# A change to a kernel

A Trainium2 kernel in Tile. Each change is traced through the code before it is run; then its result is given, and at the end why.

## The inputs

From the reference program:

~~~python
kernel_name = 'mk_decoder_preln_d2_seqx_r4_2c236e'
~~~

The reference program's inputs, by name, type and shape:

~~~text
x: float32 [2, 1024, 256]
ctx_768: float32 [2, 64, 192]
mask_BxS2_bk0: bool [2, 64]
L0_attn_ln1_g: float32 [256]
L0_attn_ln1_b: float32 [256]
L0_attn_wq: float32 [256, 256]
L0_attn_wk: float32 [256, 256]
L0_attn_wv: float32 [256, 256]
L0_attn_wo: float32 [256, 256]
L0_attn_bo: float32 [256]
L0_attn_ln2_g: float32 [256]
L0_attn_ln2_b: float32 [256]
L0_attn_w_ff1: float32 [256, 1024]
L0_attn_b_ff1: float32 [1024]
L0_attn_w_ff2: float32 [1024, 256]
L0_attn_b_ff2: float32 [256]
L0_attn_w_d: float32 [256, 256]
L0_attn_b_d: float32 [256]
L0_xattn_ln_x_g: float32 [192]
L0_xattn_ln_x_b: float32 [192]
L0_xattn_ln_l_g: float32 [256]
L0_xattn_ln_l_b: float32 [256]
L0_xattn_qn_g: float32 [64]
L0_xattn_kn_g: float32 [64]
L0_xattn_Wq: float32 [256, 256]
L0_xattn_Wkv: float32 [512, 192]
L0_xattn_Wlkv: float32 [512, 256]
L0_xattn_Wo: float32 [256, 256]
L0_xattn_bo: float32 [256]
L0_ffn_wf: float32 [256, 256]
L0_ffn_uf: float32 [256, 256]
L0_ffn_bf: float32 [256]
L0_ffn_wi: float32 [256, 256]
L0_ffn_ui: float32 [256, 256]
L0_ffn_bi: float32 [256]
L0_ffn_wc: float32 [256, 256]
L0_ffn_uc: float32 [256, 256]
L0_ffn_bc: float32 [256]
L0_ffn_wo: float32 [256, 256]
L0_ffn_uo: float32 [256, 256]
L0_ffn_bo: float32 [256]
L0_ffn_in_c: float32 [256]
L1_attn_Wqkv: float32 [16, 256, 48]
L1_attn_bqkv: float32 [16, 48]
L1_attn_Wout: float32 [256, 256]
L1_attn_bout: float32 [256]
L1_xattn_wq: float32 [256, 256]
L1_xattn_bq: float32 [256]
L1_xattn_wk: float32 [192, 256]
L1_xattn_bk: float32 [256]
L1_xattn_wv: float32 [192, 256]
L1_xattn_bv: float32 [256]
L1_xattn_wo: float32 [256, 256]
L1_xattn_bo: float32 [256]
L1_ffn_router_w: float32 [256, 8]
L1_ffn_w0_kernel: float32 [8, 256, 1368]
L1_ffn_w1_kernel: float32 [8, 256, 1368]
L1_ffn_wo_kernel: float32 [8, 1368, 256]
~~~

## The kernel

This version passes the check below. Parts that the changes do not touch are left out, as marked.

~~~python
from contextlib import ExitStack, contextmanager
from itertools import chain, zip_longest
import concourse.bass as bass
import concourse.tile as tile
from concourse import mybir
from concourse.masks import make_identity
from concourse._compat import with_exitstack
F32 = mybir.dt.float32
BF16 = mybir.dt.bfloat16
U8 = mybir.dt.uint8
AF = mybir.ActivationFunctionType
ALU = mybir.AluOpType
AX = mybir.AxisListType
P = 128
B, N, D = 2, 1024, 256
NT = B * N // P
TB = N // P
DC = D // P
CTX, CK, CP = 64, 192, 96
FF = 1024
EPS = 1e-5
NEG = -1e30
G, E, C, SG = 8, 8, 64, 256
# ... lines 24 to 37 left out
    plan, at = {}, 0
# ... lines 39 to 52 left out
        for name, (at, ch, cols) in plan.items()
    }
def drain(steps):
    for _ in steps:
        pass
class Core:
# ... lines 59 to 70 left out
    def t(self):
        return self.ps.tile([P, 512], F32, tag="t", bufs=self.count["t"], name="ps_t")
    def o(self):
        return self.ps.tile([P, 512], F32, tag="o", bufs=self.count["o"], name="ps_o")
    def small(self, shape, tag, bufs=4):
        return self.tiny.tile(shape, F32, tag=tag, bufs=bufs, name=tag)
    def evac(self, out, in_):
# ... lines 78 to 80 left out
        else:
            self.nc.scalar.copy(out, in_)
    def vec(self, name, i=0, parts=P):
        at = VEC[name][0] + i
        return self.vecs[:parts, at : at + 1]
    def affine(self, out, in_, scale, bias, kc):
        if kc % 2 == 0:
            self.nc.vector.tensor_scalar(out, in_, scale, bias, ALU.mult, ALU.add)
        else:
            self.nc.scalar.activation(out, in_, AF.Identity, bias=bias, scale=scale)
    def rsqrt(self, v, n, parts=P):
        nc = self.nc
        if n <= 8:
            y = self.small([P, n], f"rs_y{n}")
            nc.gpsimd.tensor_tensor(y[:parts], v, self.minus_half[:parts, :n], ALU.pow)
            return y
        sd = self.small([P, n], f"rs_sd{n}")
        y = self.small([P, n], f"rs_y{n}")
        t = self.small([P, n], f"rs_t{n}")
        nc.scalar.activation(sd[:parts], v, AF.Sqrt)
        nc.vector.reciprocal(y[:parts], sd[:parts])
        nc.vector.tensor_mul(t[:parts], y[:parts], y[:parts])
        nc.vector.tensor_mul(t[:parts], t[:parts], v)
        nc.vector.tensor_scalar(t[:parts], t[:parts], -0.5, 1.5, ALU.mult, ALU.add)
        nc.vector.tensor_mul(y[:parts], y[:parts], t[:parts])
        return y
    def ln_stats(self, rows, n, twice=False, parts=P):
        nc = self.nc
        st = self.small([P, n, 6], f"ln_st{n}")
        mv = self.small([P, n, 2], f"ln_mv{n}")
        for i in range(n):
            nc.vector.bn_stats(st[:parts, i, :], rows(i))
        for i in range(n):
            nc.vector.bn_aggr(mv[:parts, i, :], st[:parts, i, :])
        ve = self.small([P, n], f"ln_ve{n}")
        nc.vector.tensor_scalar_add(ve[:parts], mv[:parts, :, 1], EPS)
        r = self.rsqrt(ve[:parts], n, parts)
        if not twice:
            return mv, r
        u = self.small([P, n], f"ln_u{n}")
        nc.vector.tensor_mul(u[:parts], r[:parts], r[:parts])
        nc.vector.tensor_mul(u[:parts], u[:parts], mv[:parts, :, 1])
        nc.vector.tensor_scalar_add(u[:parts], u[:parts], EPS)
        r2 = self.rsqrt(u[:parts], n, parts)
        rr = self.small([P, n], f"ln_rr{n}")
        nc.vector.tensor_mul(rr[:parts], r2[:parts], r[:parts])
        return mv, r, rr
    def ln_apply(self, out, in_, mv, r, i):
        self.nc.vector.tensor_scalar(
            out, in_, mv[:, i, 0:1], r[:, i : i + 1], ALU.subtract, ALU.mult
        )
    def feature_major(self, rows, dst, put=None):
        for kc in range(DC):
            tb = self.t()
            for i in range(4):
                self.nc.tensor.transpose(tb[:, i * P : (i + 1) * P], rows(i)[:, kc * P : (kc + 1) * P], self.ident)
            if put is None:
                self.evac(dst[:, kc, :], tb)
            else:
                put(dst[:, kc, :], tb, kc)
# ... lines 141 to 143 left out
    def add_row(self, four, name):
        self.nc.gpsimd.tensor_tensor(four, four, self.row(name).unsqueeze(1).to_broadcast([P, 4, D]), ALU.add)
# ... lines 146 to 150 left out
def norm_rows(k, pool, x, g, twice=False, bufs=2):
    rows = lambda i: x[:, 4 * g + i, :]
    got = k.ln_stats(rows, 4, twice)
    r = got[-1]
    xh = pool.tile([P, 4, D], F32, tag="xh", bufs=bufs, name="xh")
    for i in range(4):
        k.ln_apply(xh[:, i, :], rows(i), got[0], r, i)
    return xh
class Linear:
# ... lines 160 to 169 left out
    def turned(self, rows, out, put):
        k = self.k
        for kc in range(DC):
            tb = k.t()
            for i in range(4):
                k.nc.tensor.transpose(tb[:, i * P : (i + 1) * P], rows[:, i, kc * P : (kc + 1) * P], k.ident)
            put(out[:, kc, :], tb, kc)
    def norm(self, b, half):
# ... lines 178 to 182 left out
        mv, r, rr = k.ln_stats(rows, 4, twice=True)
        xh = self.rows4("xh").rearrange("p (t d) -> p t d", d=D)
        for i in range(4):
            k.ln_apply(xh[:, i, :], rows(i), mv, rr, i)
        self.turned(
            xh, self.hT[b][:, :, half * 512 : (half + 1) * 512],
            lambda out, in_, kc: k.affine(out, in_, k.vec("ln1_g", kc), k.vec("ln1_b", kc), kc),
        )
        for i in range(4):
            k.ln_apply(self.h0[:, 4 * g + i, :], rows(i), mv, r, i)
    def keys(self, b):
        k, nc, w = self.k, self.k.nc, self.w
        scale = 64.0 ** -0.25
        hT = self.hT[b]
        kT = self.kT[b] = self.long("kT")
        for mc in range(DC):
# ... lines 199 to 208 left out
            m = k.small([P, 1], "k_m")
            nc.vector.tensor_reduce(m, s, AX.X, ALU.max, negate=True)
            nc.vector.tensor_scalar_mul(m, m, scale)
            nc.scalar.activation(
                kT[:, mc, :], s, AF.Exp, bias=m, scale=scale, accum_out=self.ksum[:, b, mc : mc + 1]
            )
        nc.vector.reciprocal(self.ksum[:, b, :], self.ksum[:, b, :])
# ... lines 216 to 229 left out
    def values(self, b):
        vr = self.vr[b] = self.own.tile([P, TB, D], F32, tag="vr", bufs=2, name="vr")
        for g in range(2):
            s = self.rows_of(b, g, "wv")
            self.k.nc.scalar.copy(vr[:, 4 * g : 4 * g + 4, :].rearrange("p t d -> p (t d)"), s)
    def queries(self, b):
        k, nc = self.k, self.k.nc
        scale = 64.0 ** -0.25
        qT = self.qT[b] = self.long("qT")
        for g in range(2):
# ... lines 240 to 242 left out
            m, sm = k.small([P, 16], "q_m"), k.small([P, 16], "q_s")
            nc.vector.tensor_reduce(m, s, AX.X, ALU.max)
            nc.vector.tensor_tensor(q3, s, m.unsqueeze(2).to_broadcast([P, 16, 64]), ALU.subtract)
            nc.scalar.activation(qe, qe, AF.Exp, scale=scale)
            nc.vector.tensor_reduce(sm, q3, AX.X, ALU.add)
            nc.vector.reciprocal(sm, sm)
            nc.vector.tensor_tensor(q3, q3, sm.unsqueeze(2).to_broadcast([P, 16, 64]), ALU.mult)
# ... lines 250 to 253 left out
    def context(self, b):
# ... lines 255 to 257 left out
        for at in range(0, TB, 4):
# ... lines 259 to 269 left out
        for pr in range(DC):
            for i in range(TB):
                nc.tensor.matmul(
                    t[:, pr * P : (pr + 1) * P],
                    lhsT=vr[:, i, pr * P : (pr + 1) * P],
                    rhs=krs[i // 4][:, i % 4, pr * P : (pr + 1) * P],
                    start=(i == 0),
                    stop=(i == TB - 1),
                )
        for hh in range(2):
            sl = slice(hh * 64, hh * 64 + 64)
            nc.vector.tensor_copy(c[sl, :, sl], t[sl, : DC * P].rearrange("p (r d) -> p r d", r=DC)[:, :, sl])
        t = k.t()
        for pr in range(DC):
            nc.tensor.matmul(
                t[:, pr * D : (pr + 1) * D], lhsT=c[:, pr, :], rhs=w["wo"][:, pr, :], start=True, stop=True
            )
        wc = self.wc[b] = self.own.tile([P, DC, D], F32, tag=f"wc{b}", bufs=1, name=f"wc{b}")
        sums = self.ksum[:, b, :]
        nc.vector.scalar_tensor_tensor(
            wc[:64, 0, :], t[:64, :D], sums[:64, 0:1], k.row("bo")[:64], ALU.mult, ALU.add
        )
        nc.vector.tensor_scalar_mul(wc[64:, 0, :], t[64:, :D], sums[64:, 0:1])
        nc.vector.tensor_scalar_mul(wc[:, 1, :], t[:, D:], sums[:, 1:2])
    def attend(self, b):
        k, nc = self.k, self.k.nc
        for g in range(2):
            s = k.s()
            for i in range(4):
                at = (4 * g + i) * P
                for pr in range(DC):
                    nc.tensor.matmul(
                        s[:, i * D : (i + 1) * D],
                        lhsT=self.qT[b][:, pr, at : at + P],
                        rhs=self.wc[b][:, pr, :],
                        start=(pr == 0),
                        stop=(pr == DC - 1),
# ... lines 307 to 309 left out
    def front(self, g):
# ... lines 311 to 313 left out
        mv, r = k.ln_stats(rows, 4)
        xh = self.four("xh").rearrange("p (t d) -> p t d", d=D)
        for i in range(4):
            k.ln_apply(xh[:, i, :], rows(i), mv, r, i)
        hT = self.ffT[g] = self.four("hT2").rearrange("p (c n) -> p c n", c=DC)
        self.turned(
            xh, hT, lambda out, in_, kc: k.affine(out, in_, k.vec("ln2_g", kc), k.vec("ln2_b", kc), kc)
        )
    def back(self, g):
# ... lines 323 to 336 left out
        for f2 in range(4):
            fT = self.pool.tile([P, 2, 512], F32, tag="fT", bufs=4, name="fT")
            for i in range(2):
                tb = k.t()
                fc = 2 * f2 + i
                for kc in range(DC):
                    nc.tensor.matmul(
                        tb,
# ... lines 345 to 349 left out
                nc.scalar.activation(fT[:, i, :], tb, AF.Gelu_apprx_tanh, bias=k.vec("b_ff1", fc))
# ... lines 351 to 364 left out
        oT = self.four("oT").rearrange("p (c n) -> p c n", c=DC)
        for dc in range(DC):
            nc.scalar.activation(
                oT[:, dc, :], out[:, dc * 512 : (dc + 1) * 512], AF.Identity, bias=k.vec("b_ff2", dc)
# ... lines 369 to 371 left out
        nc.vector.tensor_tensor(four, four, k.row("b_d").unsqueeze(1).to_broadcast([P, 4, D]), ALU.add)
        s = k.f()
        for i in range(4):
            for c in range(DC):
                nc.tensor.matmul(
                    s[:, i * D : (i + 1) * D],
                    lhsT=oT[:, c, i * P : (i + 1) * P],
# ... lines 379 to 384 left out
    def attention(self, own):
# ... lines 386 to 407 left out
        drain(self.back(0))
        self.attend(1)
    def rest(self):
        drain(self.back(1))
        for g in range(2, 4):
            self.front(g)
class Latent:
# ... lines 415 to 417 left out
    def __init__(self, k, x, wt, pool):
# ... lines 419 to 422 left out
        self.pair1 = tile("pair1", [P, P])
        self.pair1h = tile("pair1h", [P, P], BF16)
        self.ones_h = tile("ones_h", [P, P], BF16)
        self.ident_h = tile("ident_h", [P, P], BF16)
        nc.gpsimd.memset(self.pair1, 0.0)
        for hh in range(2):
            sl = slice(hh * 64, hh * 64 + 64)
            nc.gpsimd.memset(self.pair1[sl, sl], 1.0)
        nc.gpsimd.tensor_copy(self.pair1h, self.pair1)
        nc.gpsimd.memset(self.ones_h, 1.0)
        nc.gpsimd.tensor_copy(self.ident_h, k.ident)
        self.parts = []
        for i in range(2):
# ... lines 436 to 446 stand in the diff
        cr = tile("cr", [P, CK])
        nc.sync.dma_start(out=cr, in_=ctx)
        m8 = tile("m8", [P, B * CTX], U8)
        nc.sync.dma_start(out=m8, in_=mask[0].partition_broadcast(P))
        self.mrow = tile("mrow", [P, B, CTX])
        nc.vector.tensor_copy(self.mrow.rearrange("p b n -> p (b n)"), m8)
        nc.vector.tensor_scalar(self.mrow, self.mrow, 1.0, -NEG, ALU.subtract, ALU.mult)
        c8 = tile("c8", [P, B], U8)
        for hh in range(2):
            for b in range(B):
                nc.sync.dma_start(
                    out=c8[hh * 64 : hh * 64 + 64, b : b + 1],
# ... lines 459 to 462 left out
        nc.vector.tensor_scalar(self.mcol, self.mcol, 1.0, -NEG, ALU.subtract, ALU.mult)
# ... lines 464 to 467 left out
        mv, r = k.ln_stats(lambda i: cr, 1)
        nc.vector.tensor_scalar(cr, cr, mv[:, 0, 0:1], r[:, 0:1], ALU.subtract, ALU.mult)
        yield
        tb = k.t()
        for kc in range(2):
            nc.tensor.transpose(tb[:CP, kc * P : (kc + 1) * P], cr[:, kc * CP : (kc + 1) * CP], k.ident)
        xcT = tile("xcT", [CP, 2, B, 2, CTX])
        for kc in range(2):
            for d in range(2):
                k.affine(
                    xcT[:, kc, :, d, :],
                    tb[:CP, kc * P : (kc + 1) * P].rearrange("p (b n) -> p b n", b=B),
# ... lines 480 to 482 left out
        for b in range(B):
            tb = k.t()
            for kc in range(2):
                nc.tensor.matmul(
                    tb,
# ... lines 488 to 493 left out
            sq = pool.tile([P, D], F32, tag="cksq", bufs=2, name="cksq")
            nc.scalar.copy(kt, tb[:, :D])
            for hh in range(2):
                sl = slice(hh * 64, hh * 64 + 64)
                nc.vector.tensor_copy(
                    self.vbd[sl, b, :, hh, :],
                    tb[sl, D:].rearrange("p (r h d) -> p r h d", h=2, d=64)[:, :, hh, :],
                )
            yield
            nc.vector.tensor_mul(sq, kt, kt)
            ss = k.small([P, 4], "ss4")
            nc.vector.tensor_reduce(ss, sq.rearrange("p (h d) -> p h d", d=64), AX.X, ALU.add)
            nc.vector.tensor_scalar(ss, ss, 1.0 / 64, 1e-16, ALU.mult, ALU.max)
            ri = k.rsqrt(ss, 4)
            k3 = kt.rearrange("p (h d) -> p h d", d=64)
            nc.vector.tensor_tensor(k3, k3, ri.unsqueeze(2).to_broadcast([P, 4, 64]), ALU.mult)
            tb = k.t()
            for pr in range(2):
                nc.tensor.transpose(tb[:, pr * P : (pr + 1) * P], kt[:, pr * P : (pr + 1) * P], k.ident)
            for hh in range(2):
                sl = slice(hh * 64, hh * 64 + 64)
                nc.vector.tensor_scalar_mul(
                    self.kbd[sl, b, :, hh, :],
                    tb[sl, : 2 * P].rearrange("p (r d n) -> p r d n", r=2, d=2)[:, :, hh, :],
                    self.gk[sl],
                )
            yield
# ... lines 521 to 528 stand in the diff
                for i in range(4):
                    at = (kc * 4 + i) * P
                    nc.tensor.transpose(s[:, at : at + P], xh[:, i, kc * P : (kc + 1) * P], k.ident)
            for kc in range(DC):
                k.affine(
# ... lines 534 to 542 stand in the diff
                for kc in range(DC):
                    nc.tensor.matmul(
                        s[:, i * 512 : (i + 1) * 512],
                        lhsT=lnT[:, kc, (t + i) * P : (t + i + 1) * P],
                        rhs=w["qk"][:, kc, :],
                        start=(kc == 0),
                        stop=(kc == DC - 1),
                    )
# ... lines 551 to 558 stand in the diff
        vr = self.vr[b] = keep.tile([P, TB, D], F32, tag="vr", bufs=1, name="vr")
        for t in range(0, TB, 4):
            s = k.s()
            for i in range(4):
                for kc in range(DC):
                    nc.tensor.matmul(
                        s[:, i * D : (i + 1) * D],
                        lhsT=lnT[:, kc, (t + i) * P : (t + i + 1) * P],
                        rhs=w["v"][:, kc, :],
                        start=(kc == 0),
                        stop=(kc == DC - 1),
# ... lines 570 to 577 stand in the diff
                q3, q3, ri[:, t * 8 : (t + 4) * 8].unsqueeze(2).to_broadcast([P, 32, 64]), ALU.mult
            )
            yield
        for pr in range(2):
            u = 2 * b + pr
            for tiles, name, at, g in ((self.q, "qT", 0, self.gq), (self.kt, "kT", D, self.gk)):
                dst = tiles[u] = keep.tile([P, N], F32, tag=name, bufs=2, name=name)
                s = k.s()
                for t in range(TB):
                    nc.tensor.transpose(
                        s[:, t * P : (t + 1) * P], qk[:, t, at + pr * P : at + (pr + 1) * P], k.ident
                    )
                nc.scalar.activation(dst, s, AF.Copy, scale=g)
                if pr:
# ... lines 592 to 594 left out
    def maxima(self, u):
        k, nc, pool = self.k, self.k.nc, self.late
        b, pr = divmod(u, 2)
        q, kt = self.q[u], self.kt[u]
        part = pool.tile([P, 3, TB, 2], F32, tag="part", bufs=2, name="part")
        for j in range(2):
            s = k.s()
            for i in range(4):
                nc.tensor.matmul(
                    s[:, i * P : (i + 1) * P],
                    lhsT=q[:, (4 * j + i) * P : (4 * j + i + 1) * P],
                    rhs=self.kbd[:, b, pr].rearrange("p h n -> p (h n)"),
                    start=(i == 0),
                    stop=(i == 3),
                    skip_group_check=True,
                )
            s3 = s[:, :512].rearrange("p (g n) -> p g n", n=CTX)
            nc.vector.tensor_tensor(
                s3, s3, self.mrow[:, b].unsqueeze(1).to_broadcast([P, 8, CTX]), ALU.add
            )
            nc.vector.tensor_reduce(
                part[:, 2, 4 * j : 4 * j + 4, :].rearrange("p t h -> p (t h)"), s3, AX.X, ALU.max, negate=True
            )
            yield
        for qt in range(TB):
            for half in range(2):
                s = k.s()
                s3 = s.rearrange("p (h n) -> p h n", h=2)
                for hh in range(2):
                    rows = slice(hh * 64, hh * 64 + 64)
# ... lines 625 to 631 left out
                nc.vector.tensor_reduce(part[:, half, qt, :], s3, AX.X, ALU.max, negate=True)
                yield
        m = pool.tile([P, TB, 2], F32, tag="m", bufs=2, name="m")
        nc.vector.tensor_tensor(m, part[:, 0], part[:, 1], ALU.min)
        nc.vector.tensor_tensor(m, m, part[:, 2], ALU.min)
# ... lines 637 to 641 left out
    def augment(self, u):
        k, nc, pool = self.k, self.k.nc, self.late
        tb = k.t().bitcast(BF16)
        mp = self.parts[u % 2].rearrange("p t h c -> p t (h c)")
        for t in range(TB):
            nc.tensor.transpose(tb[:, t * P : (t + 1) * P], mp[:, t, :], self.ident_h)
        rows = self.rows[u] = pool.tile([P, N], BF16, tag="mrows", bufs=2, name="mrows")
        nc.vector.tensor_copy(rows, tb)
    def product(self):
        k, nc, pool = self.k, self.k.nc, self.late
        u, j, kk, first, last, pT, acc = self.waiting.pop(0)
        b, pr = divmod(u, 2)
        if first:
            self.o = k.o()
        if kk < TB:
            for hh in range(2):
                h = 2 * pr + hh
                nc.tensor.matmul(
                    self.o[hh * 64 : hh * 64 + 64, :],
                    lhsT=self.vr[b][:, kk, h * 64 : (h + 1) * 64],
                    rhs=pT[:, hh, :],
                    start=first,
                    stop=last,
                    skip_group_check=True,
                )
        else:
            nc.tensor.matmul(
                self.o, lhsT=self.vbd[:, b, pr].rearrange("p h d -> p (h d)"), rhs=pT[:, 0, :],
                start=first, stop=last, skip_group_check=True,
            )
            self.text_pT = pT
# ... lines 673 to 689 stand in the diff
        q, kt, rows = self.q[u], self.kt[u], self.rows[u]
        for j in range(2):
            cols = slice(j * 512, (j + 1) * 512)
            acc = pool.tile([P, 2, 512], F32, tag="acc", bufs=2, name="acc")
            for n, kk in enumerate([TB] + list(range(TB))):
                s = k.s()
                pT = pool.tile([P, 2, 512], F32, tag="pT", bufs=5, name="pT")
                if kk == TB:
                    nc.tensor.matmul(
                        s[:, :512], lhsT=self.kbd[:, b, pr].rearrange("p h n -> p (h n)"), rhs=q[:, cols],
                        start=True, stop=False,
                    )
                    nc.tensor.matmul(s[:, :512], lhsT=self.pair1h, rhs=rows[:, cols], start=False, stop=True)
                    nc.scalar.activation(pT[:, 0, :], s[:, :512], AF.Exp, bias=self.mcol[:, b : b + 1])
                else:
                    s3 = s.rearrange("p (h n) -> p h n", h=2)
                    for i in range(2):
                        for hh in range(2):
                            hr = slice(hh * 64, hh * 64 + 64)
                            nc.tensor.matmul(
                                s3[:, hh, :],
                                lhsT=self.ones_h[hr, :] if i else kt[hr, kk * P : (kk + 1) * P],
                                rhs=rows[hr, cols] if i else q[hr, cols],
                                start=(i == 0),
                                stop=(i == 1),
                            )
                    nc.scalar.activation(pT, s3, AF.Exp)
                    if n == 1:
                        before = pT
# ... lines 719 to 724 stand in the diff
                yield
    def finish(self, b):
        k, nc, x = self.k, self.k.nc, self.x
        for j in range(2):
            s = k.s()
            for i in range(4):
                for c in range(DC):
                    nc.tensor.matmul(
                        s[:, i * D : (i + 1) * D],
                        lhsT=self.oT[(b, j)][:, c, i * P : (i + 1) * P],
                        rhs=self.w["wo"][:, c, :],
                        start=(c == 0),
                        stop=(c == DC - 1),
                    )
            four = x[:, b * TB + 4 * j : b * TB + 4 * j + 4, :]
            nc.vector.tensor_tensor(four, four, s.rearrange("p (t d) -> p t d", t=4), ALU.add)
            yield
    def start(self, ctx, mask):
        text, prepare = self.text(ctx, mask), self.prepare(0)
        next(text)
# ... lines 745 to 747 left out
    def run(self, late):
        def drain(steps):
            for _ in steps:
                pass
        self.late, self.oT = late, {}
# ... lines 753 to 755 left out
        def max_step():
# ... lines 757 to 762 left out
            next(ahead)
            made += 1
            if i == n - 1:
                drain(ahead)
# ... lines 767 to 774 left out
        for u in range(units):
# ... lines 776 to 778 left out
            for i in range(n):
                if u == 2 and i == 4:
                    side = self.finish(0)
                if u != 0 or i < n - self.LEAD:
                    max_step()
                next(attend)
                next(side, None)
                if u + 1 < units and i == n - self.LEAD + 2:
                    self.augment(u + 1)
            drain(attend)
            if u == 0:
                drain(side)
                for _ in range(self.LEAD):
                    max_step()
# ... lines 793 to 799 stand in the diff
    with tc.tile_pool(name="cell", bufs=1) as pool:
        k.tiny = pool
        xT = pool.tile([P, DC, B * N], F32, tag="xT", bufs=1, name="xT")
        for g in range(NT // 4):
            xh = norm_rows(k, pool, x, g)
            k.feature_major(lambda i: xh[:, i, :], xT[:, :, g * 512 : (g + 1) * 512])
        gb = pool.tile([P, 3, DC], F32, tag="gb", bufs=1, name="gb")
        for gi, (u, bias) in enumerate((("uf", "bf"), ("ui", "bi"), ("uc", "bc"))):
            for mc in range(DC):
                o = k.o()
                for kc in range(DC):
                    nc.tensor.matmul(
# ... lines 812 to 817 left out
                nc.vector.tensor_add(gb[:, gi, mc : mc + 1], o[:, 0:1], k.vec(bias, mc))
        state = None
        for step in range(2):
            new = pool.tile([P, DC, N], F32, tag="state", bufs=2, name="state")
            for nb in range(2):
                cols = slice(nb * 512, (nb + 1) * 512)
                for mc in range(DC):
# ... lines 825 to 827 left out
                    for gi, (wn, un, bias) in enumerate((("wf", "uf", "bf"), ("wi", "ui", "bi"), ("wc", "uc", "bc"))):
# ... lines 829 to 840 left out
                        nc.scalar.activation(
                            gt, outs[gi], AF.Tanh if gi == 2 else AF.Sigmoid,
                            bias=k.vec(bias, mc) if step else gb[:, gi, mc : mc + 1],
# ... lines 844 to 850 left out
                    else:
                        nc.vector.scalar_tensor_tensor(
                            new[:, mc, cols], f, k.vec("in_c", mc), i, ALU.mult, ALU.add
                        )
            state = new
        for t in range(NT):
            rows = slice((t % TB) * P, (t % TB + 1) * P)
# ... lines 858 to 866 left out
class Causal:
# ... lines 868 to 870 left out
    def __init__(self, k, x, wt, pool):
# ... lines 872 to 876 left out
        at = VEC["sq_b"][0]
# ... lines 878 to 880 left out
        for i in range(2):
            m = pool.tile([P, TB, 4, 32], F32, tag=f"mneg{i}", bufs=1, name=f"mneg{i}")
# ... lines 883 to 888 left out
    def prepare(self, b):
        k, nc, pool, x = self.k, self.k.nc, self.pool, self.x
        xT = self.xT[b] = pool.tile([P, DC, N], F32, tag="xT", bufs=2, name="xT")
        vr = self.vr[b] = pool.tile([P, TB, 16, 32], F32, tag="vr", bufs=2, name="vr")
        nc.gpsimd.memset(vr, 0.0)
        nc.gpsimd.memset(vr[:, :, :, AUG], 1.0)
        for g in range(2):
            xh = norm_rows(k, pool, x, 2 * b + g, bufs=1)
# ... lines 897 to 899 left out
            for kc in range(DC):
                for i in range(4):
                    at = (kc * 4 + i) * P
                    nc.tensor.transpose(s[:, at : at + P], xh[:, i, kc * P : (kc + 1) * P], k.ident)
            nc.scalar.copy(xT[:, :, g * 512 : (g + 1) * 512], s.rearrange("p (c n) -> p c n", c=DC))
            yield
        for t in range(0, TB, 4):
# ... lines 907 to 916 left out
            nc.vector.tensor_tensor(
                vr[:, t : t + 4, :, :16],
                s.rearrange("p (t h d) -> p t h d", t=4, d=16),
                self.bv.rearrange("p (h d) -> p h d", d=16).unsqueeze(1).to_broadcast([P, 4, 16, 16]),
                ALU.add,
            )
            yield
    def project(self, u):
        k, nc, pool = self.k, self.k.nc, self.pool
        b, grp = divmod(u, 4)
        for name, tiles, bias, scale in (
            ("k", self.kt, k.vec("sk_b", grp), 1.0),
            ("q", self.q, self.qb[:, grp : grp + 1], 0.25),
        ):
# ... lines 931 to 941 left out
            nc.scalar.activation(dst, s, AF.Identity, bias=bias, scale=scale)
            yield
    def plan(self):
        b = []
        for j in range(2):
            for kk in list(range(4 * j, 4 * j + 4)) + list(range(4 * j)):
                b += [(j, kk, pr, max(0, kk * P - j * 512)) for pr in (1, 0)]
        left = [(qt, half, pr) for qt in range(TB) for half in range(qt // 4 + 1) for pr in range(2)]
        wide = lambda qt, half: min(512, (qt + 1) * P - half * 512)
        a = [None] * len(b)
        for i, (_, _, pr, q0) in enumerate(b):
            pick = next(e for e in left if wide(*e[:2]) == 512 - q0 and e[2] != pr)
# ... lines 954 to 956 left out
    def maxima(self, u):
        k, nc, pool = self.k, self.k.nc, self.pool
        q, kt, m = self.q[u], self.kt[u], self.mneg[u % 2]
        part = pool.tile([P, 2, 4, 4], F32, tag="part", bufs=2, name="part")
        for qt, half, pr, n in self.a:
# ... lines 962 to 964 left out
            for hh in range(2):
                rows = slice((2 * pr + hh) * 32, (2 * pr + hh) * 32 + 32)
# ... lines 967 to 973 left out
            if at + n == (qt + 1) * P:
                nc.vector.tensor_tensor(
                    s3[:, :, n - P : n],
                    s3[:, :, n - P : n],
                    k.causal.unsqueeze(1).to_broadcast([P, 2, P]),
                    ALU.add,
                )
            two = slice(2 * pr, 2 * pr + 2)
            out = m[:, qt, two, AUG] if qt < 4 else part[:, half, qt - 4, two]
            nc.vector.tensor_reduce(out, s3[:, :, :n], AX.X, ALU.max, negate=True)
            yield
        nc.vector.tensor_tensor(m[:, 4:, :, AUG], part[:, 0], part[:, 1], ALU.min)
    def augment(self, u):
# ... lines 987 to 989 left out
        for t in range(TB):
            nc.tensor.transpose(s[:, t * P : (t + 1) * P], m[:, t, :], k.ident)
        nc.vector.tensor_tensor(self.q[u], self.q[u], s, ALU.add)
    def product(self):
# ... lines 994 to 998 left out
        cols = slice(q0, 512) if first else slice(mid, 512) if self.half else slice(q0, mid)
        for hh in range(4):
            nc.tensor.matmul(
# ... lines 1002 to 1006 left out
                skip_group_check=True,
# ... lines 1008 to 1012 left out
        if last:
            nc.scalar.copy(oS[:, grp, j * 512 : (j + 1) * 512], self.o)
    def attend(self, u):
# ... lines 1016 to 1021 left out
        for j, kk, pr, q0 in self.b:
            if pr:
                pts = {}
            pT = pts[pr] = pool.tile([P, 2, 512], F32, tag="pT", bufs=7, name="pT")
            heads = []
            for hh in range(2):
                rows = slice((2 * pr + hh) * 32, (2 * pr + hh) * 32 + 32)
# ... lines 1029 to 1039 left out
            if kk >= 4 * j:
                nc.gpsimd.affine_select(
                    out=pT[:, :, q0 : q0 + P], in_=pT[:, :, q0 : q0 + P], compare_op=ALU.is_ge,
                    fill=0.0, base=0, pattern=[[0, 2], [1, P]], channel_multiplier=-1,
# ... lines 1044 to 1046 left out
            if pr == 0:
# ... lines 1048 to 1050 left out
    def finish(self, b):
        k, nc, pool, x = self.k, self.k.nc, self.pool, self.x
        oS = self.oS[b]
        for t in range(0, TB, 2):
            s = k.s()
            for i in range(2):
                for grp in range(4):
                    at = i * 512 + grp * P
                    nc.tensor.transpose(s[:, at : at + P], oS[:, grp, (t + i) * P : (t + i + 1) * P], k.ident)
            s3 = s.rearrange("p (t h d) -> p t h d", t=2, d=32)
            rd = k.small([P, 2, 16], "rd")
            nc.vector.reciprocal(rd, s3[:, :, :, AUG])
            y = pool.tile([P, 2, D], F32, tag="y", bufs=1, name="y")
            nc.vector.tensor_tensor(
                y.rearrange("p t (h d) -> p t h d", d=16),
                s3[:, :, :, :16],
                rd.unsqueeze(3).to_broadcast([P, 2, 16, 16]),
                ALU.mult,
            )
            yield
            s = k.s()
            for c in range(DC):
                for i in range(2):
                    at = (c * 2 + i) * P
                    nc.tensor.transpose(s[:, at : at + P], y[:, i, c * P : (c + 1) * P], k.ident)
            yT = pool.tile([P, DC, 2 * P], F32, tag="yT", bufs=2, name="yT")
            nc.scalar.copy(yT.rearrange("p c n -> p (c n)"), s[:, :512])
            yield
            for i in range(2):
                for c in range(DC):
                    nc.tensor.matmul(
                        s[:, 512 + i * D : 512 + (i + 1) * D],
                        lhsT=yT[:, c, i * P : (i + 1) * P],
                        rhs=self.w["wo"][:, c, :],
                        start=(c == 0),
                        stop=(c == DC - 1),
                    )
            two = x[:, b * TB + t : b * TB + t + 2, :]
            nc.vector.tensor_tensor(two, two, s[:, 512:].rearrange("p (t d) -> p t d", t=2), ALU.add)
            yield
    def run(self):
        def drain(steps):
            for _ in steps:
                pass
        drain(self.prepare(0))
        drain(self.project(0))
# ... lines 1097 to 1099 left out
        def max_step():
# ... lines 1101 to 1106 left out
            next(ahead)
            made += 1
            if i == n - 1:
                drain(ahead)
# ... lines 1111 to 1113 left out
        drain(self.project(1))
# ... lines 1115 to 1117 left out
        for u in range(units):
# ... lines 1119 to 1122 left out
            for i in range(n):
                if u == 4 and i == 4:
                    side = self.finish(0)
                max_step()
                next(attend)
                if i in (10, 14):
                    next(project, None)
                if i % 3 == 2:
                    next(side, None)
                if u + 1 < units and i == n - self.LEAD + 1:
                    self.augment(u + 1)
            drain(attend)
            drain(project)
            if u == 1:
                drain(side)
        while self.waiting:
            self.product()
        drain(side)
        drain(self.finish(1))
# ... lines 1142 to 1145 left out
class Cross:
    def __init__(self, k, x, wt, pool):
# ... lines 1148 to 1153 left out
        for base, step, mult in ((0, -16, 1), (15, 16, -1)):
            nc.gpsimd.affine_select(
                out=self.own, in_=self.own, compare_op=ALU.is_ge, fill=0.0, base=base,
                pattern=[[step, 8], [0, CTX]], channel_multiplier=mult,
# ... lines 1158 to 1162 left out
        self.to_heads = tile("to_heads", [P, 8, 32])
        nc.gpsimd.memset(self.to_heads, 0.0)
        flat = self.to_heads.rearrange("p j n -> p (j n)")
        for hh in range(2):
            for at in (hh, hh + 16):
                nc.gpsimd.memset(flat[hh * 64 : hh * 64 + 64, at : at + 239 : 34], 1.0)
        self.to_rows = tile("to_rows", [P, DC, 8, 16])
        nc.gpsimd.memset(self.to_rows, 1.0)
        for q in range(4):
            part = self.to_rows[q * 32 : q * 32 + 32]
            for sign in (1, -1):
                nc.gpsimd.affine_select(
                    out=part, in_=part, compare_op=ALU.is_ge, fill=0.0, base=0,
                    pattern=[[-8 * sign, DC], [-sign, 8], [0, 16]], channel_multiplier=sign,
                )
        self.parts = []
        for hh in range(2):
# ... lines 1180 to 1183 left out
        at = VEC["xq_b"][0]
        nc.vector.tensor_scalar_mul(self.qb, k.vecs[:, at : at + 2], 0.25)
        self.q, self.xh = {}, {}
    def text(self, ctxT):
# ... lines 1188 to 1202 left out
        for b in range(B):
# ... lines 1204 to 1221 left out
            for c in range(DC):
                nc.vector.scalar_tensor_tensor(
                    self.keys[:, b, c],
                    s[:, c * CTX : (c + 1) * CTX].unsqueeze(1).to_broadcast([P, 8, CTX]),
                    k.vec("xk_b", c), self.own, ALU.add, ALU.mult,
                )
            for hh in range(2):
                rows = slice(hh * 64, hh * 64 + 64)
                of = lambda t: t.rearrange("p (c g h d) -> p c g h d", c=DC, h=2, d=16)[:, :, :, hh, :]
                nc.vector.tensor_tensor(
                    self.values[rows, b, :, :, hh, :], of(s[rows, 512 : 512 + D]), of(bv[rows]), ALU.add
                )
            yield
    def norm(self, u):
        k, nc, pool = self.k, self.k.nc, self.pool
        four = self.x[:, 4 * u : 4 * u + 4, :]
        st = k.small([P, 4, 6], "st", 2)
        mv = k.small([P, 4, 2], "mv", 2)
        ve = k.small([P, 4], "ve", 2)
        for i in range(4):
            nc.vector.bn_stats(st[:, i, :], four[:, i, :])
            if i % 2:
                yield
        for i in range(4):
            nc.vector.bn_aggr(mv[:, i, :], st[:, i, :])
        nc.vector.tensor_scalar_add(ve, mv[:, :, 1], EPS)
        r = k.rsqrt(ve, 4)
        yield
        xh = self.xh[u] = pool.tile([P, 4, D], F32, tag="xh", bufs=2, name="xh")
        for i in range(4):
            k.ln_apply(xh[:, i, :], four[:, i, :], mv, r, i)
# ... lines 1253 to 1256 left out
    def front(self, u):
        k, nc, pool = self.k, self.k.nc, self.pool
        b = u // 2
        xh = self.xh.pop(u)
        s = k.s()
        for kc in range(DC):
            for i in range(4):
                at = (kc * 4 + i) * P
                nc.tensor.transpose(s[:, at : at + P], xh[:, i, kc * P : (kc + 1) * P], k.ident)
        xT = pool.tile([P, DC, 512], F32, tag="xT", bufs=2, name="xT")
        nc.scalar.copy(xT, s.rearrange("p (c n) -> p c n", c=DC))
# ... lines 1268 to 1279 left out
        nc.vector.tensor_scalar(q[:, 0, :], s[:, :512], k.vec("xq_b", 0), 0.25, ALU.add, ALU.mult)
        nc.scalar.activation(q[:, 1, :], s[:, 512:], AF.Identity, bias=self.qb[:, 1:2], scale=0.25)
        yield
        m = pool.tile([P, 4, 16], F32, tag="m", bufs=2, name="m")
        for i in range(4):
# ... lines 1285 to 1293 left out
            nc.vector.tensor_reduce(
                m[:, i, :], s.rearrange("p (h n) -> p h n", n=CTX), AX.X, ALU.max, negate=True
            )
            if i == 3:
                mp = self.parts[u % 2]
                for part in range(3):
                    nc.vector.tensor_copy(mp[:, :, :, part], m)
                    if part < 2:
                        nc.vector.tensor_tensor(m, m, mp[:, :, :, part], ALU.subtract)
            yield
    def back(self, u):
# ... lines 1305 to 1307 left out
        tb = k.t().bitcast(BF16)
        mp = self.parts[u % 2].rearrange("p t h d -> p t (h d)")
        for c in range(DC):
            for i in range(4):
                at = (c * 4 + i) * P
                nc.tensor.transpose(tb[:, at : at + P], mp[:, i, c * P : (c + 1) * P], self.ident_h)
        rows = pool.tile([P, DC, 512], BF16, tag="mrows", bufs=2, name="mrows")
        nc.vector.tensor_copy(rows.rearrange("p c n -> p (c n)"), tb)
        yield
        pTs = []
        for c in range(DC):
            pair = [k.s(), k.s()]
            for i in range(2):
                for g in range(4):
                    gr = slice(g * 32, g * 32 + 32)
# ... lines 1323 to 1335 left out
        s, sums = k.s(), k.t()
# ... lines 1337 to 1346 left out
        nc.scalar.copy(os.rearrange("p c n -> p (c n)"), s)
        yield
        for c in range(DC):
            for g in range(4):
                for t in range(4):
                    nc.tensor.matmul(
                        sums[t * 32 : t * 32 + 32, :P],
                        lhsT=self.to_heads[:, 4 * c + g, :],
# ... lines 1355 to 1358 left out
        rs = pool.tile([P, P], F32, tag="rs", bufs=2, name="rs")
        nc.vector.reciprocal(rs, sums[:, :P])
# ... lines 1361 to 1363 left out
        for c in range(DC):
            for t in range(4):
                tr = slice(t * 32, t * 32 + 32)
                at = t % 2 * 512 + c * P
                nc.tensor.matmul(
                    pair[t // 2][:, at : at + P],
                    lhsT=self.to_rows[tr, c].rearrange("p h d -> p (h d)"),
                    rhs=rs[tr, :],
# ... lines 1372 to 1374 left out
        for i in range(2):
            of = lambda v: v[:, :, i * D : (i + 1) * D].rearrange("p c (t n) -> p c t n", n=P)
            nc.vector.tensor_tensor(
                of(yT), of(os), pair[i].rearrange("p (t m n) -> p m t n", t=2, n=P)[:, :DC], ALU.mult
# ... lines 1379 to 1391 left out
        nc.vector.tensor_tensor(four, four, s.rearrange("p (t d) -> p t d", t=4), ALU.add)
        yield
    def run(self, ctxT):
        def drain(steps):
            for _ in steps:
                pass
        units = 2 * B
        text = self.text(ctxT)
        next(text)
        drain(self.norm(0))
        drain(text)
        front = self.front(0)
        next(front)
        next(front)
        drain(self.norm(1))
        drain(front)
        before = iter(())
        for u in range(units):
# ... lines 1410 to 1412 left out
            for step in "bfbfbnfofbnfnbfbn":
                next({"b": back, "f": front, "n": norm, "o": before}[step], None)
            for steps in (front, norm):
                drain(steps)
            before = back
        drain(before)
# ... lines 1419 to 1422 left out
class Experts:
# ... lines 1424 to 1448 left out
    def first_max(self, v, mask, best, tmp):
        nc = self.k.nc
        nc.vector.tensor_reduce(best, v, AX.X, ALU.max)
        nc.vector.tensor_tensor(tmp, v, best.unsqueeze(2).to_broadcast([P, NT, E]), ALU.is_equal)
        nc.vector.tensor_mul(tmp, tmp, self.rank)
        m = self.r.tile([P, NT], F32, tag="fm", bufs=2, name="fm")
        nc.vector.tensor_reduce(m, tmp, AX.X, ALU.max)
        nc.vector.tensor_tensor(mask, tmp, m.unsqueeze(2).to_broadcast([P, NT, E]), ALU.is_equal)
    def route(self, x, xn, pool, fp):
# ... lines 1458 to 1465 left out
        for g in range(NT // 4):
            rows = lambda i: x[:, 4 * g + i, :]
            mv, rs = k.ln_stats(rows, 4)
            for i in range(4):
                k.ln_apply(xn[:, 4 * g + i, :], rows(i), mv, rs, i)
# ... lines 1471 to 1483 left out
        nc.gpsimd.iota(self.rank, pattern=[[0, NT], [-1, E]], base=E, channel_multiplier=0,
                       allow_small_or_imprecise_dtypes=True)
        base = r("base")
        nc.gpsimd.iota(base, pattern=[[0, NT], [C, E]], base=0, channel_multiplier=0,
                       allow_small_or_imprecise_dtypes=True)
        bc = lambda v: v.unsqueeze(2).to_broadcast([P, NT, E])
# ... lines 1490 to 1492 left out
        nc.vector.tensor_reduce(mx, lg3, AX.X, ALU.max)
        nc.vector.tensor_tensor(raw, lg3, bc(mx), ALU.subtract)
        nc.scalar.activation(raw, raw, AF.Exp)
        nc.vector.tensor_reduce(sm, raw, AX.X, ALU.add)
        nc.vector.reciprocal(sm, sm)
        nc.vector.tensor_tensor(raw, raw, bc(sm), ALU.mult)
        g1, g2 = self.gates
        self.first_max(raw, m1, g1, tmp)
        nc.vector.tensor_scalar(rest, m1, -1.0, 1.0, ALU.mult, ALU.add)
# ... lines 1502 to 1504 left out
        def before(mask):
            tb = k.t()
            out = tb[:, : NT * E].rearrange("p (h g e) -> p h g e", h=2, e=E)
            nc.tensor.matmul(out[:, 0], lhsT=k.strict, rhs=flat(mask)[:, 0], start=True, stop=True)
            nc.tensor.matmul(out[:, 1], lhsT=k.strict, rhs=flat(mask)[:, 1], start=True, stop=False)
            nc.tensor.matmul(out[:, 1], lhsT=k.ones, rhs=flat(mask)[:, 0], start=False, stop=True)
# ... lines 1511 to 1513 left out
        tb = k.t()
        tot = tb[:, : G * E].rearrange("p (g e) -> p g e", e=E)
        nc.tensor.matmul(tot, lhsT=k.ones, rhs=flat(m1)[:, 0], start=True, stop=False)
        nc.tensor.matmul(tot, lhsT=k.ones, rhs=flat(m1)[:, 1], start=False, stop=True)
        cnt = fp.tile([P, G, E], F32, tag="cnt", bufs=1, name="cnt")
        nc.vector.tensor_scalar_min(cnt, tot, float(C))
        for i, (m, gate, slot) in enumerate(zip((m1, m2), self.gates, self.slots)):
            if i:
                nc.vector.tensor_tensor(
                    flat(pos), before(m2), cnt.unsqueeze(1).to_broadcast([P, 2, G, E]), ALU.add
# ... lines 1524 to 1541 left out
    def combine(self, cp, cT, t):
# ... lines 1543 to 1550 left out
        tb = k.t()
# ... lines 1552 to 1557 left out
    def run_in(self, pool, x, out):
# ... lines 1559 to 1563 left out
        nc.gpsimd.iota(self.iota[1].rearrange("p (q h c) -> p q h c", h=2, c=C),
                       pattern=[[2 * C, E // 2], [-C, 2], [1, C]], base=C, channel_multiplier=0,
# ... lines 1566 to 1591 left out
        with tc.tile_pool(name="moe_hid", bufs=1) as hp:
            for e in range(E):
# ... lines 1594 to 1612 left out
                for sp in range(2):
                    o = k.o()
                    for i in range(2):
                        st = 2 * sp + i
# ... lines 1617 to 1652 left out
def decoder_kernel(ctx: ExitStack, tc: tile.TileContext, a, out):
    nc = tc.nc
    const = ctx.enter_context(tc.tile_pool(name="const", bufs=1))
# ... lines 1656 to 1666 left out
    k.ones = const.tile([P, P], F32, tag="ones", name="ones")
    nc.gpsimd.memset(k.ones, 1.0)
    k.ones_row = k.ones[0:1, :]
    k.minus_half = const.tile([P, 8], F32, tag="minus_half", name="minus_half")
# ... lines 1671 to 1740 left out
    for name, (at, ch, cols) in plan.items():
# ... lines 1742 to 1752 left out
def _arrays(i):
    import numpy as np
    i = {n: np.asarray(v) for n, v in i.items()}
    A, X, R, S, Y, M = "L0_attn_", "L0_xattn_", "L0_ffn_", "L1_attn_", "L1_xattn_", "L1_ffn_"
    wqkv = i[S + "Wqkv"].transpose(1, 0, 2)
    bqkv = i[S + "bqkv"]
    sq, sk, sv = (wqkv[:, :, n * 16 : n * 16 + 16].reshape(D, D) for n in range(3))
# ... lines 1760 to 1769 left out
    for n, (at, cols) in VEC.items():
        v = vec[n].reshape(cols, -1).T
        vecs[: v.shape[0], at : at + cols] = v
    row = {
        "bo": i[A + "bo"], "b_d": i[A + "b_d"], "xa_bo": i[X + "bo"],
        "cell_bo": i[R + "bo"], "bout": i[S + "bout"], "xb_bo": i[Y + "bo"], "sv_b": bv, "xv_b": i[Y + "bv"],
    }
# ... lines 1777 to 1817 left out
~~~

## The check

Each version is built for the chip and then run in the instruction-level simulator with its race detector on. The run must end, and the outputs must be finite and agree with the reference within bounds. A version can fail by a data race, a semaphore race, a deadlock, NaN or inf, wrong values, a read of memory that it has not written, or a refusal by the build. The simulator fills memory that was never written with NaN and refuses most reads of bytes that still belong to an earlier tile. Tile gives a tile its slot at its first write; tiles of one tag take their slots in the order in which the code first writes them, while other ready work may be reordered; a deadlock over slots is found when the kernel is built.

## Change 1, to the kernel above

~~~diff
--- before.py
+++ after.py
@@ -436,11 +436,22 @@
             m = tile(f"mparts{i}", [P, TB, 2, 64], BF16)
             nc.gpsimd.memset(m, 0.0)
             self.parts.append(m)
+        self.to_heads = tile("to_heads", [P, 48])
+        nc.gpsimd.memset(self.to_heads, 0.0)
+        nc.gpsimd.memset(self.to_heads[:, 16:32], 1.0)
+        self.to_rows = tile("to_rows", [P, 4, 2, 64])
+        nc.gpsimd.memset(self.to_rows, 1.0)
+        for sign in (1, -1):
+            nc.gpsimd.affine_select(
+                out=self.to_rows, in_=self.to_rows, compare_op=ALU.is_ge, fill=0.0, base=0,
+                pattern=[[-32 * sign, 4], [-16 * sign, 2], [0, 64]], channel_multiplier=sign,
+            )
         self.gk = k.vec("kn_g")
         self.gq = tile("gq", [P, 1])
         nc.vector.tensor_scalar_mul(self.gq, k.vec("qn_g"), 0.125)
         self.q, self.kt, self.vr, self.rows = {}, {}, {}, {}
         self.waiting = []
+        self.undivided = None
     def text(self, ctx, mask):
         k, nc, pool, w = self.k, self.k.nc, self.pool, self.w
         tile = lambda name, shape, dt=F32: pool.tile(shape, dt, tag=name, bufs=1, name=name)
@@ -521,8 +532,31 @@
     def prepare(self, b):
         k, nc, pool, x, w = self.k, self.k.nc, self.pool, self.x, self.w
         lnT = pool.tile([P, DC, N], F32, tag="lnT", bufs=1, name="lnT")
+        st, mv = k.small([P, TB, 6], "pr_st", 1), k.small([P, TB, 2], "pr_mv", 1)
+        u, rr, nm = (k.small([P, TB], f"pr_{n}", 1) for n in ("u", "rr", "nm"))
+        for i in range(TB):
+            nc.vector.bn_stats(st[:, i, :], x[:, 8 * b + i, :])
+            if i == 3:
+                yield
+        for i in range(TB):
+            nc.vector.bn_aggr(mv[:, i, :], st[:, i, :])
+        nc.vector.tensor_scalar_add(u, mv[:, :, 1], EPS)
+        r = k.rsqrt(u, TB)
+        yield
+        nc.vector.tensor_mul(u, r, r)
+        nc.vector.tensor_mul(u, u, mv[:, :, 1])
+        nc.vector.tensor_scalar_add(u, u, EPS)
+        r2 = k.rsqrt(u, TB)
+        yield
+        nc.vector.tensor_mul(rr, r2, r)
+        nc.vector.scalar_tensor_tensor(nm, mv[:, :, 0], -1.0, rr, ALU.mult, ALU.mult)
         for g in range(2):
-            xh = norm_rows(k, pool, x, 2 * b + g, twice=True, bufs=1)
+            xh = pool.tile([P, 4, D], F32, tag="xh", bufs=1, name="xh")
+            for i in range(4):
+                j = 4 * g + i
+                nc.scalar.activation(
+                    xh[:, i, :], x[:, 8 * b + j, :], AF.Identity, bias=nm[:, j : j + 1], scale=rr[:, j : j + 1]
+                )
             yield
             s = k.s()
             for kc in range(DC):
@@ -534,9 +568,10 @@
                     lnT[:, kc, g * 512 : (g + 1) * 512], s[:, kc * 512 : (kc + 1) * 512],
                     k.vec("ln_l_g", kc), k.vec("ln_l_b", kc), kc,
                 )
-            yield
+        yield
         qk = pool.tile([P, TB, 512], F32, tag="qk", bufs=1, name="qk")
-        ss = pool.tile([P, TB * 8], F32, tag="ss", bufs=2, name="ss")
+        ss = pool.tile([P, TB * 8], F32, tag="ss", bufs=1, name="ss")
+        ri = pool.tile([P, TB * 8], F32, tag="ri", bufs=1, name="ri")
         for t in range(0, TB, 2):
             s = k.s()
             for i in range(2):
@@ -551,8 +586,11 @@
             sq = pool.tile([P, 1024], F32, tag="sq", bufs=1, name="sq")
             nc.scalar.activation(sq, s, AF.Square)
             nc.scalar.copy(qk[:, t : t + 2, :].rearrange("p t n -> p (t n)"), s)
-            nc.vector.tensor_reduce(
-                ss[:, t * 8 : (t + 2) * 8], sq.rearrange("p (h d) -> p h d", d=64), AX.X, ALU.add
+            two = ss[:, t * 8 : (t + 2) * 8]
+            nc.vector.tensor_reduce(two, sq.rearrange("p (h d) -> p h d", d=64), AX.X, ALU.add)
+            nc.vector.tensor_scalar(two, two, 1.0 / 64, 1e-16, ALU.mult, ALU.max)
+            nc.gpsimd.tensor_tensor(
+                ri[:, t * 8 : (t + 2) * 8], two, k.minus_half[:, 0:1].to_broadcast([P, 16]), ALU.pow
             )
             yield
         keep = self.late if b else pool
@@ -570,8 +608,6 @@
                     )
             nc.scalar.copy(vr[:, t : t + 4, :].rearrange("p t d -> p (t d)"), s)
             yield
-        nc.vector.tensor_scalar(ss, ss, 1.0 / 64, 1e-16, ALU.mult, ALU.max)
-        ri = k.rsqrt(ss, TB * 8)
         for t in range(0, TB, 4):
             q3 = qk[:, t : t + 4, :].rearrange("p t (h d) -> p (t h) d", d=64)
             nc.vector.tensor_tensor(
@@ -673,17 +709,34 @@
         if not last:
             return
         sums = k.t()
-        nc.tensor.matmul(sums, lhsT=self.pair1, rhs=self.text_pT[:, 0, :], start=True, stop=False, skip_group_check=True)
-        for hh in range(2):
-            nc.tensor.matmul(
-                sums[hh * 64 : hh * 64 + 64, :], lhsT=k.ones[:, :64], rhs=acc[:, hh, :],
-                start=False, stop=True, skip_group_check=True,
-            )
+        for i in range(3):
+            lhsT = (self.pair1[:, 48:80], self.to_heads[:, 16:48], self.to_heads[:, 0:32])[i]
+            rhs = (self.text_pT[:, 0, :], acc[:, 0, :], acc[:, 1, :])[i]
+            for t in range(4):
+                nc.tensor.matmul(
+                    sums[t * 32 : t * 32 + 32, :P], lhsT=lhsT, rhs=rhs[:, t * P : (t + 1) * P],
+                    start=(i == 0), stop=(i == 2),
+                )
         if pr == 0:
             self.oT[(b, j)] = pool.tile([P, 2, 512], F32, tag=f"oT{j}", bufs=1, name=f"oT{j}")
-        rs = pool.tile([P, 512], F32, tag="rs", bufs=2, name="rs")
-        nc.vector.reciprocal(rs, sums)
-        nc.vector.tensor_tensor(self.oT[(b, j)][:, pr, :], self.o, rs, ALU.mult)
+        out = self.oT[(b, j)][:, pr, :]
+        nc.scalar.copy(out, self.o)
+        rs = pool.tile([P, P], F32, tag="rs", bufs=2, name="rs")
+        nc.vector.reciprocal(rs, sums[:, :P])
+        self.undivided = (out, rs)
+    def divide(self):
+        if self.undivided is None:
+            return
+        k, nc = self.k, self.k.nc
+        out, rs = self.undivided
+        self.undivided = None
+        tb = k.t()
+        for t in range(4):
+            nc.tensor.matmul(
+                tb[:, t * P : (t + 1) * P], lhsT=self.to_rows[:, t].rearrange("p h d -> p (h d)"), rhs=rs,
+                start=True, stop=True,
+            )
+        nc.vector.tensor_tensor(out, out, tb, ALU.mult)
     def attend(self, u):
         k, nc, pool = self.k, self.k.nc, self.late
         b, pr = divmod(u, 2)
@@ -719,6 +772,7 @@
                     else:
                         add = nc.gpsimd if n % 2 else nc.vector
                         add.tensor_tensor(acc, before if n == 2 else acc, pT, ALU.add)
+                self.divide()
                 self.waiting.append((u, j, kk, n == 0, n == TB, pT, acc))
                 if len(self.waiting) > self.LAG:
                     self.product()
@@ -793,7 +847,10 @@
         while self.waiting:
             self.product()
         drain(side)
-        drain(self.finish(1))
+        finish = self.finish(1)
+        next(finish)
+        self.divide()
+        drain(finish)
 def recurrent_cell(k, x, wt):
     nc, tc = k.nc, k.tc
     w = views(wt, W_CELL)
~~~

### Trace

1. Hunks in order.
- `__init__`: new SBUF tiles `to_heads` [128,48] and `to_rows` [128,4,2,64], both written on GpSimd; `undivided = None`.
- `prepare`, statistics: all 8 row tiles at once, tags `pr_st`, `pr_mv`, `pr_u`, `pr_rr`, `pr_nm` (bufs 1), `rs_y8`; `xh` by ScalarE Identity.
- One `yield` moved out of the g loop; `ss` bufs 1; new `ri` [128,64].
- `ri` formed per pair of tiles by GpSimd `pow`.
- The whole-tile `rsqrt(ss, 64)` removed.
- `product`: `sums` packed as 4 quadrants × 128 columns; `out` copied undivided; `rs` [128,128]; new `divide` on PSUM tag "t".
- `attend`: `self.divide()` on every step.
- End of `run`: `next(finish)`, `self.divide()`, `drain(finish)`.

2. Constants. `to_heads` is 1 in columns 16..31. `[:, 16:48]` gives ones in outputs 0..15, and `[:, 0:32]` gives ones in outputs 16..31. `pair1[:, 48:80]`: columns 48..63 are 1 on partitions 0..63, columns 64..79 on partitions 64..127. So row 32t+m of `sums` holds head 0 for m<16 and head 1 for m≥16, for queries of block t. `to_rows`: sign 1 keeps p−32t−16h ≥ 0, sign −1 keeps the negation ≥ 0. The result is 1 only at p = 32t+16h, which is the first row of that head's range.

3. Do the four groups in one bank clear each other? Order is i outer, t inner; i=0 issues four `start` matmuls on partitions 0..31, 32..63, 64..95, 96..127. The Trainium skill, "PSUM — Partial Sum Buffer", states that a first matmul clears the written-bits of the bank only over the quadrants it writes, and that groups in different quadrants are independent. Each has M=32 and K=128, so these are column tiles, not row tiles. All 128 partitions × 128 columns are written before `reciprocal(rs, sums[:, :P])`. Every row holds a sum of exponentials for one head, so no zero row feeds inf into the `to_rows` matmul.

4. `divide`. Each matmul writes its own 128 columns with `start=True, stop=True`; nothing accumulates. Output partition h·64+d, column t·128+n equals `rs[32t+16h, n]`, matching the layout of `self.o`. `tensor_tensor(out, out, tb)` has one PSUM input, on VectorE. `nc.scalar.copy(out, self.o)` is PSUM to SBUF in fp32. Legal operands throughout.

5. Normalisation. Old: (x − mean)·rr. New: rr·x + nm with nm = −mean·rr, and rr = r2·r with r2 = rsqrt(r²·var + EPS), the same as `ln_stats(twice=True)`. `rsqrt(u, 8)` takes the `n <= 8` branch and `minus_half` is [P,8]. Tag `rs_y8` has 4 buffers; r and r2 take two. The overwrite of `u` after the GpSimd read is a tracked dependency. `ri` slices: t = 0,2,4,6 write columns 0..15 up to 48..63, all before the reads `ri[:, t*8:(t+4)*8]` at 0..31 and 32..63. The broadcast exponent is an SBUF operand on GpSimd. Yields in the first part: old 2 per g = 4; new 1+1+1+2+1 = 6. The driving lines 745 to 747 and 776 to 778 are left out; `drain(side)` at u == 0 is printed.

6. Is every deferred division issued before its reader in the steady state? Each unit has 2 × 9 = 18 steps. In a step, `divide()` comes before `product()`, and `product()` runs only when `len(self.waiting) > self.LAG`. The value of LAG is left out. Call it L. The last product of (u, j) is issued L steps after its append, and `divide()` follows one step later. Last products are 9 apart, so inside `attend` `undivided` is never overwritten. For batch 0: the last entry of (u=1, j=1) is appended at u=1, i=17, multiplied at u=2, i=L−1, divided at i=L. `finish(0)` starts at i=4: j=0 at i=4, j=1 at i=5, each after `next(attend)`. For L ≤ 5 the division precedes the read of `oT[(0,1)]`. `pT` has `bufs=5`, and L+1 tiles are live when the product is issued, which points to L ≤ 4.

7. The tail, u=3 (b=1, pr=1). j=0 entries are appended at i=0..8, j=1 at i=9..17. Last product of j=0 at i=8+L, its division at i=9+L ≤ 17 for L ≤ 8. After the loop L entries wait, the final one with `last` true. `while self.waiting: self.product()` calls no `divide()`, and only that final entry sets `undivided` = (`oT[(1,1)][:,1,:]`, rs). `next(finish)` handles j=0 and reads `oT[(1,0)]`: pr=0 divided during u=2, pr=1 divided as above. Then `self.divide()` scales `oT[(1,1)][:,1,:]`; its pr=0 half was divided at u=3, i=L. `drain(finish)` reads it for j=1 afterwards in program order. The line `self.divide()` between the two closes the suspicion. With L=0 the product falls at i=17 and the same line covers it.

8. Slot reuse of `oT{j}`, bufs 1. `oT[(1,0)]` is first written at u=2, i=8+L, after `finish(0)` j=0 at i=4. `oT[(1,1)]` is first written at u=3, i=L−1, after i=5 of u=2. The dictionary key differs per b, so no read picks the wrong tile. The release of the batch 0 tile waits on matmuls issued earlier in the program.

9. Tag "t" pressure. `sums` is released by the reciprocal in the same call; `tb` in `divide` is written on the next step and released by the VectorE multiply. That multiply needs `out` from the ScalarE copy issued earlier. Even with one slot, each release precedes the next first write in program order. `augment` also uses "t" and finishes within its call. `rs` with 2 buffers holds one pending tile at a time. `self.o` is now released by the copy, earlier than before.

10. `pr_*` with bufs 1 in `k.tiny`: `prepare(1)` rewrites them after `prepare(0)` has issued its readers; `ss` and `ri` likewise. `xh` bufs 1: g=1 writes after the g=0 transposes. There is no longer a yield between the affine of g=0 and the `xh` of g=1, which alters interleaving only. `prepare(1)` reads `x[:, 8..15]`, which `finish(1)` changes only at the end.

11. Space. Added per partition: 192 + 2048 + 256 bytes and about 0.5 KiB of small tags. The total cannot be formed, but the change removes more than it adds. The 12 `sums` matmuls drop `skip_group_check`; each output region has a start at i=0 and a stop at i=2, and the check itself is not printed.

12. Weighing. No fault follows from the printed lines. The riskiest new access is the read of `oT[(1,1)][:, 1, :]` in `finish(1)`, closed by `self.divide()` placed before `drain(finish)`. Next come the read of `oT[(0,1)]` at i=5, which depends on the unprinted LAG, and a refusal of the interleaved `sums` groups. The forecast is a pass.

Verdict before the run: it passes the check (chance of passing: 77 in 100).

### Result

The version passed the check. It also gave the right result on a Trainium2 chip.

## Why change 1 passed

A near version failed with a data race:

~~~text
PsumBankConflict: PSUM bank conflict (core 0): PE WRITE(ps_t_1774) and the earlier PE WRITE(ps_t_1774) both use PSUM bank 6, partitions 0-31, and nothing orders them: the earlier instruction is PE instruction #786 and engine PE is only synchronized with PE instructions through #769. PSUM collision: two Tensor Engine matmuls from different row tiles (stationary operands at SBUF partitions 0 and 32, tiling mode 32x128) write the same PSUM bank quadrant (partitions 0-127 and 0-127) without ordering. The PE array runs different row tiles of one tiling mode concurrently; on trn2 this is NRT error 1004 (PSUM_COLLISION) at 4 or more fp32 columns per matmul and silently wrong sums at 1-2 columns.
[cut]
~~~

From that version to this one:

~~~diff
--- before.py
+++ after.py
@@ -440,13 +440,11 @@
         nc.gpsimd.memset(self.to_heads, 0.0)
         nc.gpsimd.memset(self.to_heads[:, 16:32], 1.0)
-        self.to_rows = tile("to_rows", [P, 2, 64])
+        self.to_rows = tile("to_rows", [P, 4, 2, 64])
         nc.gpsimd.memset(self.to_rows, 1.0)
-        for q in range(4):
-            part = self.to_rows[q * 32 : q * 32 + 32]
-            for sign in (1, -1):
-                nc.gpsimd.affine_select(
-                    out=part, in_=part, compare_op=ALU.is_ge, fill=0.0, base=0,
-                    pattern=[[-16 * sign, 2], [0, 64]], channel_multiplier=sign,
-                )
+        for sign in (1, -1):
+            nc.gpsimd.affine_select(
+                out=self.to_rows, in_=self.to_rows, compare_op=ALU.is_ge, fill=0.0, base=0,
+                pattern=[[-32 * sign, 4], [-16 * sign, 2], [0, 64]], channel_multiplier=sign,
+            )
         self.gk = k.vec("kn_g")
         self.gq = tile("gq", [P, 1])
@@ -735,8 +733,6 @@
         tb = k.t()
         for t in range(4):
-            tr = slice(t * 32, t * 32 + 32)
             nc.tensor.matmul(
-                tb[:, t * P : (t + 1) * P],
-                lhsT=self.to_rows[tr].rearrange("p h d -> p (h d)"), rhs=rs[tr, :],
+                tb[:, t * P : (t + 1) * P], lhsT=self.to_rows[:, t].rearrange("p h d -> p (h d)"), rhs=rs,
                 start=True, stop=True,
             )
~~~

The weakest place is `divide`, where four matmuls write one PSUM tile `tb` of tag "t", one bank, back to back. The Trainium skill, "PSUM — Partial Sum Buffer", states that different column tiles may share a bank, but different row tiles may not write one bank at the same time, and software has to order them.

The near version used `lhsT=self.to_rows[tr]` and `rhs=rs[tr, :]` with `tr = slice(t * 32, t * 32 + 32)`. That makes four row tiles of K=32, starting at partitions 0, 32, 64 and 96, each writing partitions 0-127 of `tb`. The message names this shape: `ps_t_1774`, bank 6, stationary operands at partitions 0 and 32, tiling mode 32x128. Partitions 0 and 32 are the start partitions of t=0 and t=1.

This version uses `lhsT=self.to_rows[:, t]` and `rhs=rs`, so every matmul contracts over all 128 partitions from partition 0, and no row tiles exist. The block is selected by data instead: `pattern=[[-32 * sign, 4], [-16 * sign, 2], [0, 64]]` leaves a 1 only at p = 32t+16h. The full contraction multiplies every row of `rs`, which is safe because all 128 rows are reciprocals of nonzero sums.

The passing `Cross.back` also uses `rs[tr, :]`, but sends each t to another bank through `pair[t // 2]` and `t % 2 * 512`.

The trace in hindsight. The forecast was right, but step 4 closed `divide` on accumulation and layout and never asked whether its four writes to one bank are row tiles; only step 3 asked that, for `sums`. Steps 2, 3 and 7 carried the rest.

Step 6 undercounts in "L+1 tiles are live when the product is issued": the tile kept as `self.text_pT` is read again by the `sums` matmuls of the last product, so it holds one more `pT` slot and the count reaches L+2. Its claim on `undivided` holds: `divide` clears it before the next last product sets it, so no pending value is lost.

Steps 5, 6, 7 and 8 rested on left-out lines, the drivers and LAG; step 6 guessed L ≤ 4. The result settles those doubts, the space total and the `sums` matmuls without `skip_group_check`.

To carry over. When a change adds several matmuls into one PSUM tile, check the start partition and K of each `lhsT` and `rhs`: slices at different 32-partition offsets are row tiles, and two row tiles of one tiling mode must not write the same PSUM bank quadrant without an explicit order. A full 128-partition contraction with a selecting mask avoids this, provided every row of the moving operand is written and finite.
